# Single-head and multi-head attention with two gated expert feed-forward layers

A Trainium2 kernel in raw Bass, and a series of changes to it. Each change is traced through the code, then its result is given.

The kernel makes `ITERS` = 2 trips, each over two slots of 512 tokens that the sync engine loads into `xs` and `zs` and stores back to `t["out"]`. The tensor engine forms products from high and low halves with `prod3` and writes six rotating PSUM banks and two accumulators. The scalar engine or the vector engine writes the high half of a result, and the vector engine or GpSimd subtracts it to get the low half. Every engine runs its own stream, and the order between them comes from semaphores. A `Signal` turns a trip and a named step into a count: `full` says that a bank has been written, `read` that it has been emptied, and `take` waits for the earlier reads before a bank is filled again.

## The inputs

The reference program's inputs, by name, type and shape:

~~~text
x: float32 [32, 64, 128]
ctx_1024: float32 [32, 64, 128]
mask_BxS2_bf1: bool [32, 64]
L0_attn_Wq: float32 [128, 128]
L0_attn_bq: float32 [128]
L0_attn_Wk: float32 [128, 128]
L0_attn_bk: float32 [128]
L0_attn_Wv: float32 [128, 128]
L0_attn_bv: float32 [128]
L0_xattn_Wq: float32 [128, 128]
L0_xattn_bq: float32 [128]
L0_xattn_Wk: float32 [128, 128]
L0_xattn_bk: float32 [128]
L0_xattn_Wv: float32 [128, 128]
L0_xattn_bv: float32 [128]
L0_xattn_Wo: float32 [128, 128]
L0_xattn_bo: float32 [128]
L0_ffn_Wq: float32 [128, 128]
L0_ffn_bq: float32 [128]
L0_ffn_Wk: float32 [128, 128]
L0_ffn_bk: float32 [128]
L0_ffn_Wv: float32 [128, 128]
L0_ffn_bv: float32 [128]
L0_ffn_Wo: float32 [128, 128]
L0_ffn_bo: float32 [128]
L0_ffn_Wg: float32 [128, 8]
L0_ffn_bg: float32 [8]
L0_ffn_W1: float32 [8, 128, 512]
L0_ffn_b1: float32 [8, 512]
L0_ffn_W2: float32 [8, 512, 128]
L0_ffn_b2: float32 [8, 128]
L1_attn_w_qkv: float32 [128, 384]
L1_attn_b_qkv: float32 [384]
L1_attn_w_out: float32 [128, 128]
L1_attn_b_out: float32 [128]
L1_xattn_Wq: float32 [128, 128]
L1_xattn_bq: float32 [128]
L1_xattn_Wk: float32 [128, 128]
L1_xattn_bk: float32 [128]
L1_xattn_Wv: float32 [128, 128]
L1_xattn_bv: float32 [128]
L1_xattn_Wo: float32 [128, 128]
L1_xattn_bo: float32 [128]
L1_xattn_g0: float32 [128]
L1_xattn_b0: float32 [128]
L1_xattn_g1: float32 [128]
L1_xattn_b1: float32 [128]
L1_ffn_router_w: float32 [8, 128]
L1_ffn_w_gate: float32 [8, 256, 128]
L1_ffn_w_up: float32 [8, 256, 128]
L1_ffn_w_down: float32 [8, 128, 256]
~~~

## The kernel

This version passes the check below. Parts that the changes do not touch are left out, as marked.

~~~python
from contextlib import ExitStack
import concourse.bass as bass
from concourse import mybir
F32 = mybir.dt.float32
F16 = mybir.dt.float16
BF16 = mybir.dt.bfloat16
U8 = mybir.dt.uint8
ALU = mybir.AluOpType
ACT = mybir.ActivationFunctionType
AX = mybir.AxisListType.X
P = 128
D = 128
SEQ = 64
BATCH = 32
TOKENS = BATCH * SEQ
CHUNK = 512
TILES = CHUNK // P
SEQS = CHUNK // SEQ
SLOTS = 2
ITERS = TOKENS // (CHUNK * SLOTS)
HEADS = 16
HD = D // HEADS
PAIRS = HEADS // 2
GROUPS = 4
E = 8
D0 = 512 // P
F1 = 256 // P
BANKS = 6
VRING = 3
RING = 4
VSTEP = 188
VBACK = 60
VW = 32 + PAIRS * (VSTEP + 1)
EPS = 1e-5
MHA_SCALE = float(HD) ** -0.5
ONE_SCALE = (0.125, float(D) ** -0.5)
MASKED = -1e8
LINKS = 152
W_ONE = {(0, "q"): 0, (0, "k"): 1, (0, "v"): 2, (1, "q"): 3, (1, "k"): 4, (1, "v"): 5, (1, "o"): 6}
W_MHA = {(m, w): 7 + 4 * m + n for m in range(3) for n, w in enumerate("qkvo")}
NPROJ = 19
# ... lines 42 to 48 left out
NW = W_DN1 + E * F1 * D
R_ONE = {(0, "v"): 0, (1, "v"): 1, (1, "o"): 2}
R_MHA = {(m, w): 3 + 2 * m + n for m in range(3) for n, w in enumerate("vo")}
R_G0 = 9 * D
R_B2 = R_G0 + E
NR = R_B2 + D
C_ONE = {(0, "q"): 0, (0, "k"): 1, (1, "q"): 2, (1, "k"): 3}
C_MHA = {(m, w): 4 + 2 * m + n for m in range(3) for n, w in enumerate("qk")}
C_B1 = 10
C_PART = C_B1 + E * D0
NC = C_PART + 2
K_ID, K_PERM, K_CROSS, K_ROPE, K_SIGN = 0, 128, 256, 384, 448
K_IOTA = K_SIGN + 1
K_LN = K_IOTA + E
NK = K_LN + 4 * D
S_SEL, S_ONES, NS = 0, PAIRS * D, PAIRS * D + D
def row_of(h, i):
    p, j = h % 2, h // 2
    return 64 * (j // 4) + 32 * p + 4 * i + j % 4
def vcol_of(h, i):
    return 64 * (h % 2) + 8 * (h // 2) + i
def schedule():
    def tr(name):
        for s in range(SLOTS):
            yield ("bank", ("T", name, s))
            yield ("split", ("T", name, s))
# ... lines 75 to 127 left out
    def ffn(f):
        for s in range(SLOTS):
            yield ("bank", ("g", f, s))
        if f == 0:
            for s in range(SLOTS):
                yield ("bank", ("gt", s))
                yield ("bank", ("gb", s))
        inner = (D0, F1)[f]
        n = SLOTS * E * inner
        for i in range(n + FLAG):
            if i < n:
                yield ("bank", ("up", f, i))
                if f == 1:
                    yield ("bank", ("ga", f, i))
                yield ("ring", ("h", f, i))
            if i >= FLAG and (i - FLAG) % inner == 0:
                yield ("acc", ("y", f, (i - FLAG) // inner))
    yield from tr("c")
    yield from tr("x0")
    yield from single(0)
    yield from tr("x1")
    yield from mha(0)
    yield from tr("x2")
    yield from single(1)
    yield from tr("x3")
    yield from ffn(0)
    yield from tr("x4")
    yield from mha(1)
    yield from tr("x5")
    yield from mha(2)
    yield from tr("x6")
    yield from ffn(1)
FLAG = 3
class Signal:
    def __init__(self, sem, steps, inc=1):
        self.sem, self.steps, self.inc = sem, list(steps), inc
        self.at = {x: n for n, x in enumerate(self.steps)}
    def after(self, it, step):
        return it * (len(self.steps) * self.inc) + (self.at[step] + 1) * self.inc
def build(nc, t):
    plan = list(schedule())
    banks = [x for k, x in plan if k == "bank"]
    accs = [x for k, x in plan if k == "acc"]
    splits = [x for k, x in plan if k == "split"]
    rings = [x for k, x in plan if k == "ring"]
    bank_at = {x: n for n, x in enumerate(banks)}
    acc_at = {x: n for n, x in enumerate(accs)}
    ring_at = {x: n for n, x in enumerate(rings)}
    n_tiles = SLOTS * TILES
    lns = ["l0", "l1", "l2", "l3", "la", "lb", "l4", "l5"]
    links = [0]
    ctx = ExitStack()
    with ctx:
        def sb(name, shape, dt):
            return ctx.enter_context(nc.sbuf_tensor(name, shape, dt))
        def sem(name):
            return ctx.enter_context(nc.semaphore(name))
# ... lines 185 to 227 left out
        gtr = qh[:, :, 0]
        bank = [ctx.enter_context(nc.psum_tensor(f"bank{i}", [P, CHUNK], F32)) for i in range(BANKS)]
        acc = [ctx.enter_context(nc.psum_tensor(f"acc{i}", [P, CHUNK], F32)) for i in range(2)]
        kd = [nc.dram_tensor(f"k_scratch{s}", [P, GROUPS, CHUNK], F16, kind="Internal").ap() for s in range(SLOTS)]
        qd = [nc.dram_tensor(f"q_scratch{s}", [P, GROUPS, CHUNK], F16, kind="Internal").ap() for s in range(SLOTS)]
        stage = [kstack[:, s].rearrange("p v g u t -> p (v g u t)").bitcast(F32) for s in range(SLOTS)]
        SW = GROUPS * 4 * CHUNK // 2
        pieces = [(o, min(SW, NW - o)) for o in range(0, NW, SW)]
        consts_in = sem("consts_in")
        stage_in = [sem(f"stage_in{i}") for i in range(2)]
        rot_done, w_hi, w_lo = sem("rot_done"), sem("w_hi"), sem("w_lo")
        small_prep, pool_prep = sem("small_prep"), sem("pool_prep")
        dve_link = sem("dve_link")
        pool_cleared = sem("pool_cleared")
        aggr_turn = sem("aggr_turn")
        prep_link = sem("prep_link")
        pairs = lambda xs_: [(x, s) for x in xs_ for s in range(SLOTS)]
        chunk_in = [Signal(sem(f"chunk_in{s}"), ["in"], 64) for s in range(SLOTS)]
        stored = Signal(sem("stored"), range(SLOTS), 16)
        full = [Signal(sem(f"bank_full{b}"), banks[b::BANKS]) for b in range(BANKS)]
        read = [Signal(sem(f"bank_read{b}"), banks[b::BANKS]) for b in range(BANKS)]
        acc_full = [Signal(sem(f"acc_full{b}"), accs[b::2]) for b in range(2)]
        acc_read = [Signal(sem(f"acc_read{b}"), accs[b::2]) for b in range(2)]
        hi = Signal(sem("split_hi"), splits)
        from_sbuf = [x for x in splits if x[0] in ("p", "mo") or x[:2] in (("q", 0), ("k", 0), ("mk", 0))]
        lo = Signal(sem("split_lo"), from_sbuf)
        hidden = [r for r in rings if r[0] == "h"]
        r_hi = Signal(sem("ring_hi"), hidden)
        r_lo = Signal(sem("ring_lo"), rings)
        ends = {r: (("pv", r[1], r[2] // 2) if r[0] == "t" else ("y", r[1], r[2] // (D0, F1)[r[1]])) for r in rings
                if (r[0] == "t" and r[2] % 2 and r[3]) or (r[0] == "h" and (r[2] + 1) % (D0, F1)[r[1]] == 0)}
        r_used = Signal(sem("ring_used"), [r for r in rings if r not in ends])
        f32_ready = Signal(sem("f32_ready"), [(w_, 0, s) for s in range(SLOTS) for w_ in "qk"]
                           + [(k, m, s) for k, m in (("p", 0), ("mk", 0), ("mo", 0), ("p", 1), ("mo", 1), ("mo", 2)) for s in range(SLOTS)])
        smax = Signal(sem("softmax_max"), pairs(range(2)))
        sexp = Signal(sem("softmax_exp"), pairs(range(2)))
        kq_stored = {x: [Signal(sem(f"{x}_stored{s}"), range(3), 64) for s in range(SLOTS)] for x in "kq"}
        k_in = [Signal(sem(f"k_stacked{s}"), range(3), 64) for s in range(SLOTS)]
        q_in = [Signal(sem(f"q_stacked{s}"), range(3), 16) for s in range(SLOTS)]
        halves3 = [(m, h) for m in range(3) for h in range(n_tiles // 2)]
        max_split = Signal(sem("max_split"), [(m, i) for m in range(3) for i in range(n_tiles)])
# ... lines 269 to 278 left out
        block = ctx.enter_context(nc.Block())
        def wait(eng, it, sig, step):
            eng.wait_ge(sig.sem, sig.after(it, step))
        def ring_of(table, sigs, name):
            return sigs[table[name] % len(sigs)]
        def bank_of(name):
            return bank[bank_at[name] % BANKS]
        def acc_of(name):
            return acc[acc_at[name] % 2]
        def wait_full(eng, it, name):
            sig = ring_of(bank_at, full, name) if name in bank_at else ring_of(acc_at, acc_full, name)
            wait(eng, it, sig, name)
        def wait_read(eng, it, name):
            sig = ring_of(bank_at, read, name) if name in bank_at else ring_of(acc_at, acc_read, name)
            wait(eng, it, sig, name)
        def wait_lo(eng, it, name):
            if name in lo.at:
                wait(eng, it, lo, name)
            else:
                wait_read(eng, it, name)
        def wait_used(eng, it, ri):
            r = rings[ri]
            if r in ends:
                wait_full(eng, it, ends[r])
            else:
                wait(eng, it, r_used, r)
        def bank_read(name):
            return (ring_of(bank_at, read, name) if name in bank_at else ring_of(acc_at, acc_read, name)).sem
        def flat(buf, s):
            return buf[:, s].rearrange("p t d -> p (t d)")
        def tiled(ap, n=TILES):
            return ap.rearrange("p (t d) -> p t d", t=n)
        def spread(ap, n):
            return ap.unsqueeze(2).broadcast_to([ap.shape[0], ap.shape[1], n])
        def repeat(ap, n):
            return ap.unsqueeze(1).broadcast_to([ap.shape[0], n, ap.shape[1]])
        def v_dst(i, k, p):
            return vm[64 * p:64 * p + 64, i % VRING, k, :, 32 * p:32 * p + PAIRS * (VSTEP + 1)].rearrange(
                "q s (j w) -> q s j w", j=PAIRS)[:, :, :, 0:4 * HD:4]
        def v_src(name, p):
            return bank_of(name)[64 * p:64 * p + 64, 0:128].rearrange("q (s j i) -> q s j i", s=2, i=HD)
        single_dst = {"v": qstack, "q": qh, "k": kh, "p": kh, "o": oh}
        @block.sync
        def _(sp):
            zf = zs[:].rearrange("p s t d -> p (s t d)")
            yf = ys[:].rearrange("p s t d -> p (s t d)")
            sp.dma_start(kc[:], t["consts"]).then_inc(consts_in, 16)
            sp.dma_start(cb[:], t["col_bias"]).then_inc(consts_in, 16)
            sp.dma_start(r32[:].rearrange("p r c -> p (r c)")[:, 0:NS], t["consts16"]).then_inc(consts_in, 16)
            sp.dma_start(yf[:, 0:1024], t["row_bias"][:, 0:1024]).then_inc(consts_in, 16)
            sp.dma_start(zf[:, 0:NR - 1024], t["row_bias"][:, 1024:NR]).then_inc(consts_in, 16)
            for n, (o, c) in enumerate(pieces):
                if n >= 2:
                    sp.wait_ge(w_lo, n - 1)
                sp.dma_start(stage[n % 2][:, 0:c], t["weights"][:, o:o + c]).then_inc(stage_in[n % 2], 16)
            sp.wait_ge(small_prep, 1)
            with sp.Fori(0, ITERS) as it:
                sp.wait_ge(stored.sem, it * (16 * SLOTS))
                for s in range(SLOTS):
                    base = it * (SLOTS * CHUNK) + s * CHUNK
                    sp.dma_start(xs[:, s], t["x"][bass.ds(base, CHUNK), :].rearrange("(t p) d -> p t d", p=P)).then_inc(chunk_in[s].sem, 16)
                    sp.dma_start(zs[:, s], t["ctx"][bass.ds(base, CHUNK), :].rearrange("(t p) d -> p t d", p=P)).then_inc(chunk_in[s].sem, 16)
                    sp.dma_start(kmask8[:, s], t["mask_row"][:, bass.ds(base, CHUNK)].broadcast_to([P, CHUNK])).then_inc(chunk_in[s].sem, 16)
                    sp.dma_start(mk8[:, s], t["mask_cols"][:, bass.ds(it * (SLOTS * SEQS) + s * SEQS, SEQS)]).then_inc(chunk_in[s].sem, 16)
                for m in range(3):
                    for s in range(SLOTS):
                        for x, src, dst in (("k", kh, kd), ("q", qh, qd)):
                            wait_lo(sp, it, ("m" + x, m, s))
                            view = dst[s].rearrange("(ui a b) g t -> a b ui g t", a=2, b=2)
                            for a in range(2):
                                for b in range(2):
                                    sp.dma_start(view[a, b], src[:, s, a if x == "k" else b]).then_inc(kq_stored[x][s].sem, 16)
                        wait(sp, it, kq_stored["k"][s], m)
                        for u in range(4):
                            sp.dma_start(kstack[32 * u:32 * u + 32, s, u // 2, :, u % 2, :], kd[s][32 * u:32 * u + 32].rearrange("r g (s k) -> r (g s) k", k=SEQ)).then_inc(k_in[s].sem, 16)
                        wait(sp, it, kq_stored["q"][s], m)
                        sp.dma_start(qstack[:, s], qd[s]).then_inc(q_in[s].sem, 16)
                for s in range(SLOTS):
                    base = it * (SLOTS * CHUNK) + s * CHUNK
                    wait(sp, it, normed, ("l5", s))
                    sp.dma_start(t["out"][bass.ds(base, CHUNK), :].rearrange("(t p) d -> p t d", p=P), xs[:, s]).then_inc(stored.sem, 16)
            sp.wait_ge(stored.sem, 16 * SLOTS * ITERS)
        @block.tensor
        def _(pe):
            mm = nc.tensor.matmul
            def prod3(out, left, right, first=True, last=True, check=False):
                mm(out, left(0), right(0), start=first, stop=False, skip_group_check=check)
                mm(out, left(0), right(1), start=False, stop=False, skip_group_check=check)
                return mm(out, left(1), right(0), start=False, stop=last, skip_group_check=check)
            def weight(col, n=D):
                return lambda k: w[:, k, col:col + n]
            def cols(buf, s, a, n):
                return lambda k: buf[:, s, k, a:a + n]
            def take(it, name):
                sig = ring_of(bank_at, read, name) if name in bank_at else ring_of(acc_at, acc_read, name)
                pe.wait_ge(sig.sem, it * len(sig.steps) + sig.at[name])
                return bank_of(name) if name in bank_at else acc_of(name)
            def filled(ins, name):
                sig = ring_of(bank_at, full, name) if name in bank_at else ring_of(acc_at, acc_full, name)
                ins.then_inc(sig.sem, 1)
            def transposed(it, name, src, eye=K_ID):
                o = take(it, name)
                for i in range(TILES):
                    last = nc.tensor.transpose(o[:, i * P:(i + 1) * P], src[:, i, :], kc[:, eye:eye + P])
                filled(last, name)
            def token_major(it, name, src, s, col, bias, n=D):
                o = take(it, name)
                for i in range(TILES):
                    out = o[:, i * n:(i + 1) * n]
                    last = prod3(out, cols(src, s, i * P, P), weight(col, n), last=bias is None)
                    if bias is not None:
                        last = mm(out, ones_rows[:], rb[:, bias:bias + n], start=False, stop=True)
                filled(last, name)
            def feature_major(it, name, col, src, s):
                filled(prod3(take(it, name)[:], weight(col), lambda k: src[:, s, k]), name)
            def single(it, a, tname):
                for s in range(SLOTS):
                    wait_lo(pe, it, ("T", tname, s))
                    for x in "qk":
                        feature_major(it, (x, a, s), W_ONE[a, x] * D, xt, s)
                    token_major(it, ("v", a, s), xt, s, W_ONE[a, "v"] * D, R_ONE[a, "v"] * D)
                for s in range(SLOTS):
                    wait_lo(pe, it, ("k", a, s))
                    o = take(it, ("s", a, s))
                    for i in range(TILES):
                        last = prod3(o[:, i * P:(i + 1) * P], cols(qh, s, i * P, P), cols(kh, s, i * P, P))
                    filled(last, ("s", a, s))
                for s in range(SLOTS):
                    wait_lo(pe, it, ("p", a, s))
                    o = take(it, ("pt", a, s))[:].bitcast(F16)
                    for k in range(2):
# ... lines 410 to 413 left out
                for s in range(SLOTS):
                    wait_read(pe, it, ("pt", a, s))
                    o = take(it, ("o", a, s))
                    for i in range(TILES):
# ... lines 418 to 420 left out
                if a:
                    for s in range(SLOTS):
                        wait_lo(pe, it, ("o", a, s))
                        token_major(it, ("wo", a, s), oh, s, W_ONE[a, "o"] * D, R_ONE[a, "o"] * D)
            def mha(it, m, tname):
                src_kv = xt if m == 1 else ct
                for s in range(SLOTS):
                    wait_lo(pe, it, ("T", tname, s))
                    feature_major(it, ("mk", m, s), W_MHA[m, "k"] * D, src_kv, s)
                    feature_major(it, ("mq", m, s), W_MHA[m, "q"] * D, xt, s)
                def values_of(i):
                    s = i // TILES
                    src = kh if m == 2 else src_kv
                    if m == 2:
                        wait_lo(pe, it, ("mk", m, s))
                    o = take(it, ("mv", m, i))
                    for b in range(2):
# ... lines 438 to 444 left out
                def scores(i):
                    s = i // TILES
                    if i % TILES == 0:
                        wait(pe, it, k_in[s], m)
                        wait(pe, it, q_in[s], m)
                        if m == 0:
                            wait(pe, it, masks_ready, s)
                    for hb in range(2):
                        o = take(it, ("n", m, i, hb))
# ... lines 454 to 463 left out
                def maxima_t(i):
                    wait(pe, it, max_split, (m, i))
                    o = take(it, ("mt", m, i))[:].bitcast(BF16)
                    filled(nc.tensor.transpose(o[:, 0:P], mhl[:, i % 2, :], identb[:]), ("mt", m, i))
                def scores_t(i):
                    s = i // TILES
                    wait_read(pe, it, ("mt", m, i))
                    for b in range(2):
                        c0 = (i % TILES) * P + b * SEQ
# ... lines 473 to 479 left out
                def attend(i):
                    h = i // 2
                    name = ("pv", m, h)
                    if i % 2 == 0:
                        take(it, name)
                    wait_read(pe, it, ("mv", m, i))
                    o = acc_of(name)
                    for b in range(2):
                        r = ("t", m, i, b)
                        wait(pe, it, r_lo, r)
                        ri = ring_at[r] % RING
                        sq = 2 * (i % 2) + b
# ... lines 492 to 517 left out
                if m == 2:
                    for s in range(SLOTS):
                        wait(pe, it, f32_ready, ("mo", m, s))
                        transposed(it, ("ot", s), tiled(os_[:, s]), K_PERM)
                    for s in range(SLOTS):
# ... lines 523 to 527 left out
            def ffn(it, f, tname):
                for s in range(SLOTS):
                    wait_lo(pe, it, ("T", tname, s))
                    token_major(it, ("g", f, s), xt, s, W_G1 if f else W_G0, None if f else R_G0, E)
                if f == 0:
                    for s in range(SLOTS):
                        wait(pe, it, gate_stack, s)
                        o = take(it, ("gt", s))[:].bitcast(F16)
                        for i in range(TILES):
                            last = nc.tensor.transpose(o[:, i * P:(i + 1) * P], gstack[:, s, i, :], ident16[:])
                        filled(last, ("gt", s))
                        wait_read(pe, it, ("gt", s))
                        o = take(it, ("gb", s))
                        for i in range(TILES):
                            last = mm(o[:, i * P:(i + 1) * P], gtr[:, s, i * P:(i + 1) * P], b2[:], start=True, stop=True)
                        filled(last, ("gb", s))
                inner = (D0, F1)[f]
                n = SLOTS * E * inner
                up, down = (W_UP0, W_UP1)[f], (W_DN0, W_DN1)[f]
                for i in range(n + FLAG):
                    if i < n:
                        s, c = i // (E * inner), i % (E * inner)
                        if f == 1:
                            feature_major(it, ("ga", f, i), W_GA1 + c * D, xt, s)
                        feature_major(it, ("up", f, i), up + c * D, xt, s)
                    if i >= FLAG:
                        q = i - FLAG
                        c = q % (E * inner)
                        name = ("y", f, q // inner)
                        if q % inner == 0:
                            take(it, name)
                        o = acc_of(name)
                        wait(pe, it, r_lo, ("h", f, q))
                        ri = ring_at["h", f, q] % RING
                        for ti in range(TILES):
                            last = prod3(o[:, ti * P:(ti + 1) * P], lambda k: rhl[:, ri, k, ti * P:(ti + 1) * P], weight(down + c * D),
                                         first=q % inner == 0 and ti == 0, last=q % inner == inner - 1, check=True)
                        if q % inner == inner - 1:
                            filled(last, name)
                        else:
                            last.then_inc(r_used.sem, 1)
# ... lines 569 to 578 left out
                def input_t(name, src, after):
                    for s in range(SLOTS):
                        wait(pe, it, normed, (after, s))
                        transposed(it, ("T", name, s), src[:, s])
# ... lines 583 to 595 left out
        def _(act):
            go = nc.scalar.activation
            def split_hi(it, name, dst, bias=None, f32=None):
                if f32 is None:
                    wait_full(act, it, name)
                    f32 = bank_of(name)[:]
                if bias is None:
                    go(dst, f32, ACT.Copy).then_inc(hi.sem, 1)
                else:
                    go(dst, f32, ACT.Identity, bias=cb[:, bias:bias + 1]).then_inc(hi.sem, 1)
            def transposed_hi(it, name, dst):
                for s in range(SLOTS):
                    split_hi(it, ("T", name, s), dst[:, s, 0])
            def single(it, a):
# ... lines 610 to 626 left out
                for s in range(SLOTS):
                    name = ("pt", a, s)
                    wait_full(act, it, name)
                    go(qh[:, s].rearrange("p k t -> p (k t)"), bank_of(name)[:].bitcast(F16), ACT.Copy).then_inc(bank_read(name), 1)
                if a:
                    for s in range(SLOTS):
                        split_hi(it, ("o", a, s), oh[:, s, 0])
            def mha(it, m):
# ... lines 635 to 645 left out
                def place_v(i):
                    name = ("mv", m, i)
                    wait_full(act, it, name)
                    if i >= VRING:
                        wait_used(act, it, ring_at["t", m, i - VRING, 1])
                    for p in range(2):
                        last = go(v_dst(i, 0, p), v_src(name, p), ACT.Copy)
                    last.then_inc(v_hi.sem, 1)
                for i in range(VRING):
                    place_v(i)
                for i in range(n_tiles + 3):
                    if 1 <= i <= n_tiles:
# ... lines 658 to 660 left out
                        if q >= 2:
                            wait_full(act, it, ("t", m, q - 2, 1))
                        go(mt[:, q % 2, :], bank_of(name)[:].bitcast(BF16)[:, 0:P], ACT.Copy).then_inc(bank_read(name), 1)
                    if 2 <= i < n_tiles + 2:
                        for b in range(2):
# ... lines 666 to 673 left out
                            go(r32[:, ri % RING, :], bank_of(name)[:], ACT.Exp, scale=MHA_SCALE, **bias)
                            go(rhl[:, ri % RING, 0, :], bank_of(name)[:], ACT.Exp, scale=MHA_SCALE, **bias).then_inc(bank_read(name), 1)
                    if i >= 3 and i - 3 + VRING < n_tiles:
                        place_v(i - 3 + VRING)
# ... lines 678 to 690 left out
                else:
                    for s in range(SLOTS):
                        wait_full(act, it, ("ot", s))
                        go(flat(ys, s), bank_of(("ot", s))[:], ACT.Copy).then_inc(bank_read(("ot", s)), 1)
                    transposed_hi(it, "o", xt)
                    for s in range(SLOTS):
                        name = ("mw", m, s)
                        wait_full(act, it, name)
                        go(flat(ys, s), bank_of(name)[:], ACT.Gelu).then_inc(bank_read(name), 1)
                    nc.scalar.preload_act_table_set(EXP_LN)
            def ffn(it, f):
                for s in range(SLOTS):
                    wait(act, it, gate_in, (f, s))
                    if f == 0:
                        go(gw[:, s, 1], gw[:, s, 0], ACT.Exp).then_inc(gate_exp.sem, 1)
                    else:
                        go(gw[:, s, 2:4], gw[:, s, 0:2], ACT.Exp, scale=-1.0).then_inc(gate_exp.sem, 1)
                if f == 0:
                    for s in range(SLOTS):
                        name = ("gt", s)
                        wait_full(act, it, name)
                        go(gtr[:, s], bank_of(name)[:].bitcast(F16)[:, 0:CHUNK], ACT.Copy).then_inc(bank_read(name), 1)
                n = SLOTS * E * (D0, F1)[f]
                for i in range(n + 1):
                    if i < n:
                        ri = ring_at["h", f, i]
                        name = ("ga" if f else "up", f, i)
                        wait_full(act, it, name)
                        wait(act, it, r_lo, rings[ri - RING])
                        if f == 0:
                            c = C_B1 + i % (E * D0)
                            go(r32[:, ri % RING, :], bank_of(name)[:], ACT.Relu, bias=cb[:, c:c + 1]).then_inc(bank_read(name), 1)
                        else:
                            go(r32[:, ri % RING, :], bank_of(name)[:], ACT.Silu).then_inc(bank_read(name), 1)
                    if f == 1 and i >= 1:
                        ri = ring_at["h", f, i - 1]
                        wait_read(act, it, ("up", f, i - 1))
                        wait_used(act, it, ri - RING)
                        go(rhl[:, ri % RING, 0, :], r32[:, ri % RING, :], ACT.Copy).then_inc(r_hi.sem, 1)
# ... lines 730 to 752 left out
        def _(dve):
            v = nc.vector
            def link(it, ins):
                links[0] += 1
                ins.then_inc(dve_link, 1)
                dve.wait_ge(dve_link, it * LINKS + links[0])
            def split_lo(it, name, dst, bias=None, f32=None):
                wait(dve, it, hi, name)
                if f32 is not None:
                    v.tensor_tensor(dst[:, 1], f32, dst[:, 0], ALU.subtract).then_inc(lo.sem, 1)
                elif bias is None:
                    v.tensor_tensor(dst[:, 1], bank_of(name)[:], dst[:, 0], ALU.subtract).then_inc(bank_read(name), 1)
                else:
                    v.scalar_tensor_tensor(dst[:, 1], bank_of(name)[:], cb[:, bias:bias + 1], dst[:, 0], ALU.add, ALU.subtract).then_inc(bank_read(name), 1)
            def transposed_lo(it, name, dst):
                for s in range(SLOTS):
                    split_lo(it, ("T", name, s), dst[:, s])
            def norm_stats(it, name, s, src):
                for i in range(TILES):
                    last = v.bn_stats(stats[:, s, i, :], src[:, s, i, :])
                link(it, last)
                dve.sem_inc(aggr_turn, 1)
                for i in range(TILES):
                    last = v.bn_aggr(mv[:, s, i, :], stats[:, s, i, :])
                link(it, last)
                v.tensor_scalar(ve[:, s, :], mv[:, s, :, 1], EPS, None, ALU.add).then_inc(variance.sem, 1)
            def norm_apply(it, name, s, src, dst, affine=None):
                wait(dve, it, rstd_done, (name, s))
                for i in range(TILES):
                    last = v.tensor_scalar(dst[:, s, i, :], src[:, s, i, :], mv[:, s, i, 0:1], rstd[:, s, i:i + 1], ALU.subtract, ALU.mult)
                if affine is not None:
                    c = K_LN + affine * D
                    link(it, last)
                    link(it, v.tensor_tensor(dst[:, s], dst[:, s], repeat(kc[:, c:c + D], TILES), ALU.mult))
                    last = v.tensor_tensor(dst[:, s], dst[:, s], repeat(kc[:, c + D:c + 2 * D], TILES), ALU.add)
                last.then_inc(normed.sem, 1)
            def residual_norm(it, name, step, res):
                for s in range(SLOTS):
                    wait_full(dve, it, (*step, s))
                    sem_ = bank_read((*step, s))
                    v.tensor_tensor(flat(ys, s), bank_of((*step, s))[:], flat(res, s), ALU.add).then_inc(sem_, 1)
                    wait_read(dve, it, (*step, s))
                    norm_stats(it, name, s, ys)
                for s in range(SLOTS):
                    norm_apply(it, name, s, ys, xs)
            def single(it, a):
                for s in range(SLOTS):
                    if a == 0:
                        for x, dst in (("q", qs), ("k", os_)):
                            wait_full(dve, it, (x, 0, s))
                            c = C_ONE[0, x]
                            v.scalar_tensor_tensor(tiled(dst[:, s], SEQS), tiled(bank_of((x, 0, s))[:], SEQS), cb[:, c:c + 1],
                                                   repeat(kc[:, K_ROPE:K_ROPE + SEQ], SEQS), ALU.add, ALU.mult).then_inc(bank_read((x, 0, s)), 1)
                            wait_read(dve, it, (x, 0, s))
                            dve.sem_inc(f32_ready.sem, 1)
# ... lines 808 to 813 left out
                for s in range(SLOTS):
                    name = ("s", a, s)
                    wait_full(dve, it, name)
                    if a == 0:
                        wait_lo(dve, it, ("k", a, s))
                    v.tensor_tensor(tiled(os_[:, s]), tiled(bank_of(name)[:]), repeat(kc[:, K_CROSS:K_CROSS + P], TILES), ALU.add).then_inc(bank_read(name), 1)
                    wait_read(dve, it, name)
                    link(it, v.reduce_max(sm[:, s, 0, :], tiled(os_[:, s]), AX))
# ... lines 822 to 830 left out
                else:
                    for s in range(SLOTS):
                        split_lo(it, ("o", a, s), oh[:, s])
                    for s in range(SLOTS):
                        name = ("wo", a, s)
                        wait_full(dve, it, name)
                        v.tensor_tensor(flat(zs, s), bank_of(name)[:], flat(xs, s), ALU.add).then_inc(bank_read(name), 1)
                        wait_read(dve, it, name)
                        dve.sem_inc(normed.sem, 1)
# ... lines 840 to 848 left out
            def mha(it, m):
                for s in range(SLOTS):
                    if m == 0:
                        name = ("mk", 0, s)
                        wait_full(dve, it, name)
                        c = C_MHA[0, "k"]
                        v.scalar_tensor_tensor(qs[:, s], bank_of(name)[:], cb[:, c:c + 1], kmask8[:, s], ALU.add, ALU.mult).then_inc(bank_read(name), 1)
                        wait_read(dve, it, name)
                        dve.sem_inc(f32_ready.sem, 1)
# ... lines 858 to 861 left out
                def place_v(i):
                    name = ("mv", m, i)
                    wait(dve, it, v_hi, (m, i))
                    for p in range(2):
                        last = v.tensor_tensor(v_dst(i, 1, p), v_src(name, p), v_dst(i, 0, p), ALU.subtract)
                    last.then_inc(bank_read(name), 1)
                def maxima(i):
                    s, ti = i // TILES, i % TILES
                    for hb in range(2):
                        name = ("n", m, i, hb)
                        wait_full(dve, it, name)
                        v.reduce_max(mx[:, s, ti, 8 * hb:8 * hb + 8], tiled(bank_of(name)[:], 8), AX).then_inc(bank_read(name), 1)
                    wait_read(dve, it, ("n", m, i, 1))
                    if i >= 2:
# ... lines 876 to 880 left out
                for i in range(n_tiles + 3):
# ... lines 882 to 885 left out
                    if i >= 3 and (i - 3) % 2 == 1:
# ... lines 887 to 890 left out
                        v.tensor_tensor(os_[0:64, s, c:c + 256], o[0:64, 0:256], rden[0:64, h % 2, :], ALU.mult)
                        v.tensor_tensor(os_[64:128, s, c:c + 256], o[64:128, 256:512], rden[64:128, h % 2, :], ALU.mult).then_inc(bank_read(name), 1)
                        if h % 2 == 1:
                            wait_read(dve, it, name)
# ... lines 895 to 920 left out
            def gates_dense(it, s):
# ... lines 922 to 924 left out
                link(it, v.reduce_max(gm[:, s, 0], lg, AX))
                v.tensor_tensor(gw[:, s, 0], lg, spread(gm[:, s, 0], E), ALU.subtract).then_inc(bank_read(name), 1)
                wait_read(dve, it, name)
                dve.sem_inc(gate_in.sem, 1)
# ... lines 929 to 936 left out
            def gates_top2(it, s):
# ... lines 938 to 943 left out
                def first_of(vals, top, c, onehot):
                    link(it, tt(onehot, vals, spread(top, E), ALU.is_equal))
                    link(it, stt(tmp, onehot, -float(E), iota, ALU.mult, ALU.add))
                    link(it, v.tensor_reduce(c, tmp, AX, ALU.min))
                    link(it, tt(onehot, tmp, spread(c, E), ALU.is_equal))
                def within(top, t_, keep):
                    link(it, tt(tmp, ab, spread(top, E), ALU.max))
                    link(it, stt(keep, tmp, 0.02, t_, ALU.mult, ALU.is_ge))
                v.tensor_copy(lg, bank_of(name)[:, 0:TILES * E].rearrange("p (t e) -> p t e", e=E)).then_inc(bank_read(name), 1)
                wait_read(dve, it, name)
                link(it, v.reduce_max(m1, lg, AX))
# ... lines 955 to 974 left out
            def ffn(it, f):
                for s in range(SLOTS):
                    (gates_dense, gates_top2)[f](it, s)
                if f == 0:
                    for s in range(SLOTS):
                        name = ("gb", s)
                        wait_full(dve, it, name)
                        v.tensor_tensor(flat(ys, s), bank_of(name)[:], flat(zs, s), ALU.add).then_inc(bank_read(name), 1)
                        wait_read(dve, it, name)
                        link(it, v.tensor_tensor(flat(ys, s), flat(ys, s), flat(xs, s), ALU.add))
                inner = (D0, F1)[f]
                n = SLOTS * E * inner
                for i in range(n + FLAG):
                    if i < n:
                        ri = ring_at["h", f, i]
                        f32, slot = r32[:, ri % RING, :], ri % RING
                        if f == 0:
                            wait_read(dve, it, ("up", f, i))
                            wait_used(dve, it, ri - RING)
                            v.tensor_copy(rhl[:, slot, 0, :], f32).then_inc(r_hi.sem, 1)
                        else:
                            wait_read(dve, it, ("ga", f, i))
                            wait_full(dve, it, ("up", f, i))
                            v.tensor_tensor(f32, bank_of(("up", f, i))[:], f32, ALU.mult).then_inc(bank_read(("up", f, i)), 1)
                    if i >= FLAG and (i - FLAG) % inner == inner - 1:
                        e = (i - FLAG) // inner
                        s, e = e // E, e % E
                        name = ("y", f, (i - FLAG) // inner)
                        wait_full(dve, it, name)
                        src = xs if f and e == 0 else ys
                        for ti in range(TILES):
                            last = v.scalar_tensor_tensor(ys[:, s, ti, :], acc_of(name)[:, ti * P:(ti + 1) * P], gates[:, s, ti, e:e + 1],
                                                          src[:, s, ti, :], ALU.mult, ALU.add)
                        last.then_inc(bank_read(name), 1)
                        wait_read(dve, it, name)
                        if e == E - 1:
                            norm_stats(it, ("l2", "l5")[f], s, ys)
                for s in range(SLOTS):
                    norm_apply(it, ("l2", "l5")[f], s, ys, xs)
            it = 0
            zf = zs[:].rearrange("p s t d -> p (s t d)")
            yf = ys[:].rearrange("p s t d -> p (s t d)")
            first_links = prep_link
            prep_count = [0]
            def after(ins):
                prep_count[0] += 1
                ins.then_inc(first_links, 1)
                dve.wait_ge(first_links, prep_count[0])
            dve.wait_ge(consts_in, 80)
            c16 = r32[:].rearrange("p r c -> p (r c)")
            v.tensor_copy(ident16[:], kc[:, K_ID:K_ID + P])
            v.tensor_copy(identb[:], kc[:, K_ID:K_ID + P])
            v.tensor_copy(negsel[:].rearrange("p j c -> p (j c)"), c16[:, S_SEL:S_SEL + PAIRS * P])
            v.tensor_copy(ones_rows[:], c16[:, S_ONES:S_ONES + P])
            v.memset(half[:], -0.5)
            v.tensor_copy(rb[:, 0:1024], yf[:, 0:1024])
            v.tensor_copy(rb[:, 1024:R_B2], zf[:, 0:R_B2 - 1024])
            after(v.tensor_copy(b2[:], zf[:, R_B2 - 1024:NR - 1024]))
# ... lines 1033 to 1069 left out
        def _(pool):
            g = nc.gpsimd
            def norms(it, name):
                for s in range(SLOTS):
                    wait(pool, it, variance, (name, s))
                    g.tensor_tensor(rstd[:, s, :], ve[:, s, :], half[:], ALU.pow).then_inc(rstd_done.sem, 1)
            def part_lo(it, r):
                ri = ring_at[r] % RING
                if r[0] == "t":
                    wait_read(pool, it, r)
                else:
                    wait(pool, it, r_hi, r)
                g.tensor_tensor(rhl[:, ri, 1, :], r32[:, ri, :], rhl[:, ri, 0, :], ALU.subtract).then_inc(r_lo.sem, 1)
            def mha(it, m):
                for i in range(n_tiles):
                    for b in range(2):
                        part_lo(it, ("t", m, i, b))
            def ffn(it, f):
                for i in range(SLOTS * E * (D0, F1)[f]):
                    part_lo(it, ("h", f, i))
            last = g.memset(vm[:].rearrange("p a k s c -> p (a k s c)"), 0.0)
            last = g.memset(mhl[:].rearrange("p a c -> p (a c)"), 0.0)
            last.then_inc(pool_cleared, 1)
            pool.wait_ge(pool_cleared, 1)
            for p in range(2):
                for h in range(VRING):
                    for sq in range(2):
                        for vp in range(2):
                            c = 64 + 32 * p + vp * (4 * VSTEP - VBACK - 64)
                            row = vm[64 * p:64 * p + 64, h, 0, sq, c:c + 4 * (VSTEP + 1)].rearrange("q (g w) -> q g w", g=4)
                            last = g.memset(row[:, :, 0:4 * HD:4], 1.0)
                last.then_inc(pool_cleared, 1)
                pool.wait_ge(pool_cleared, 2 + p)
            pool.wait_ge(w_lo, len(pieces))
            g.memset(kstack[:].rearrange("p s v g u t -> p (s v g u t)"), 0.0).then_inc(pool_prep, 1)
            with pool.Fori(0, ITERS) as it:
                norms(it, "l0")
                mha(it, 0)
                norms(it, "l1")
                ffn(it, 0)
                norms(it, "l2")
                mha(it, 1)
                norms(it, "l3")
                mha(it, 2)
                norms(it, "la")
                norms(it, "lb")
                norms(it, "l4")
                ffn(it, 1)
                norms(it, "l5")
EXP_LN = "natural_log_exp_and_others"
# ... lines 1120 to 1183 left out
def kernel(**inputs):
# ... lines 1185 to 1189 left out
    for name, a in _arrays(inputs).items():
        a = _np.ascontiguousarray(a)
        arrays["in_" + name] = a
        t[name] = nc.dram_tensor("in_" + name, a.shape, mybir.dt.from_np(a.dtype), kind="ExternalInput").ap()
    t["out"] = nc.dram_tensor("out", (TOKENS, D), F32, kind="ExternalOutput").ap()
# ... lines 1195 to 1198 left out
~~~

## The check

Each version is built for the chip and then run in the instruction-level simulator with its race detector on. The run must end, and the outputs must be finite and agree with the reference within bounds. A version can fail by a data race (a PSUM bank conflict among them), a semaphore race, a deadlock, NaN or inf, wrong values, a read of memory that it has not written, or a refusal by the build. The simulator fills memory that was never written with NaN and refuses most reads of bytes that still belong to an earlier tile.

## Change 1, to the kernel above

~~~diff
--- before.py
+++ after.py
@@ -159,11 +159,13 @@
     yield from ffn(1)
 FLAG = 3
 class Signal:
-    def __init__(self, sem, steps, inc=1):
-        self.sem, self.steps, self.inc = sem, list(steps), inc
+    def __init__(self, sem, steps, inc=1, base=0):
+        self.sem, self.steps, self.inc, self.base = sem, list(steps), inc, base
         self.at = {x: n for n, x in enumerate(self.steps)}
     def after(self, it, step):
-        return it * (len(self.steps) * self.inc) + (self.at[step] + 1) * self.inc
+        return it * (len(self.steps) * self.inc) + (self.base + (self.at[step] + 1) * self.inc)
+    def before(self, it, step):
+        return it * (len(self.steps) * self.inc) + (self.base + self.at[step] * self.inc)
 def build(nc, t):
     plan = list(schedule())
     banks = [x for k, x in plan if k == "bank"]
@@ -243,11 +245,11 @@
         prep_link = sem("prep_link")
         pairs = lambda xs_: [(x, s) for x in xs_ for s in range(SLOTS)]
         chunk_in = [Signal(sem(f"chunk_in{s}"), ["in"], 64) for s in range(SLOTS)]
-        stored = Signal(sem("stored"), range(SLOTS), 16)
+        stored = Signal(sem("stored"), range(SLOTS), 16, base=1)
         full = [Signal(sem(f"bank_full{b}"), banks[b::BANKS]) for b in range(BANKS)]
-        read = [Signal(sem(f"bank_read{b}"), banks[b::BANKS]) for b in range(BANKS)]
+        read = [Signal(sem(f"bank_read{b}"), banks[b::BANKS], base=1) for b in range(BANKS)]
         acc_full = [Signal(sem(f"acc_full{b}"), accs[b::2]) for b in range(2)]
-        acc_read = [Signal(sem(f"acc_read{b}"), accs[b::2]) for b in range(2)]
+        acc_read = [Signal(sem(f"acc_read{b}"), accs[b::2], base=1) for b in range(2)]
         hi = Signal(sem("split_hi"), splits)
         from_sbuf = [x for x in splits if x[0] in ("p", "mo") or x[:2] in (("q", 0), ("k", 0), ("mk", 0))]
         lo = Signal(sem("split_lo"), from_sbuf)
@@ -331,9 +333,10 @@
                 if n >= 2:
                     sp.wait_ge(w_lo, n - 1)
                 sp.dma_start(stage[n % 2][:, 0:c], t["weights"][:, o:o + c]).then_inc(stage_in[n % 2], 16)
+            sp.sem_inc(stored.sem, 1)
             sp.wait_ge(small_prep, 1)
             with sp.Fori(0, ITERS) as it:
-                sp.wait_ge(stored.sem, it * (16 * SLOTS))
+                sp.wait_ge(stored.sem, stored.before(it, 0))
                 for s in range(SLOTS):
                     base = it * (SLOTS * CHUNK) + s * CHUNK
                     sp.dma_start(xs[:, s], t["x"][bass.ds(base, CHUNK), :].rearrange("(t p) d -> p t d", p=P)).then_inc(chunk_in[s].sem, 16)
@@ -371,7 +374,7 @@
                 return lambda k: buf[:, s, k, a:a + n]
             def take(it, name):
                 sig = ring_of(bank_at, read, name) if name in bank_at else ring_of(acc_at, acc_read, name)
-                pe.wait_ge(sig.sem, it * len(sig.steps) + sig.at[name])
+                pe.wait_ge(sig.sem, sig.before(it, name))
                 return bank_of(name) if name in bank_at else acc_of(name)
             def filled(ins, name):
                 sig = ring_of(bank_at, full, name) if name in bank_at else ring_of(acc_at, acc_full, name)
@@ -1011,7 +1014,8 @@
                             norm_stats(it, ("l2", "l5")[f], s, ys)
                 for s in range(SLOTS):
                     norm_apply(it, ("l2", "l5")[f], s, ys, xs)
-            it = 0
+            for sig in read + acc_read:
+                dve.sem_inc(sig.sem, 1)
             zf = zs[:].rearrange("p s t d -> p (s t d)")
             yf = ys[:].rearrange("p s t d -> p (s t d)")
             first_links = prep_link
~~~

The change gives `Signal` a `base` offset and a `before` method, sets `base=1` on `stored`, `read` and `acc_read`, adds one starting increment to each of their semaphores, and rewrites the waits in `take` and at the loop top. Two things are to be checked: whether the closing wait on `stored.sem` covers the full count of the last store, and whether each first `take` threshold is reached.

`sp.sem_inc(stored.sem, 1)` runs once before the loop, and each store adds 16. `ITERS` is 2048 // (512 * 2) = 2 and `SLOTS` is 2, so four stores add 64 and the final count is 65. At the loop top of the second trip `stored.before(it, 0)` is 32 + 1 = 33, so both stores of the first trip have landed there. The two stores of the second trip then lift the count to 49 and to 65. The closing line still reads `sp.wait_ge(stored.sem, 16 * SLOTS * ITERS)`, which is 64.

The Trainium skill's page "DMA: Bandwidth & Descriptors" states that a DMA runs on up to 16 engines that finish independently, and that only the full 16 counts mean that all data has landed. Here 33 + 31 = 64 satisfies the wait with one of the last 32 counts missing, so part of `xs` may still be on its way to `t["out"]`.

The first `take` of each ring asks for 0 + 1 + 0 = 1, which the loop over `read + acc_read` supplies. The closing wait on `stored.sem` is a semaphore race.

Verdict: it fails with a semaphore race.

Result: the version failed with a semaphore race.

~~~text
SemaphoreRace: SP (I-11108) waits for semaphore $114 stored >= 64, which can be met part-way through SP (I-236) (incremented it to 49), SP (I-240) (incremented it to 65): on hardware the wait may pass before all of it has landed.
~~~

## Change 2, to the kernel above

~~~diff
--- before.py
+++ after.py
@@ -159,11 +159,13 @@
     yield from ffn(1)
 FLAG = 3
 class Signal:
-    def __init__(self, sem, steps, inc=1):
-        self.sem, self.steps, self.inc = sem, list(steps), inc
+    def __init__(self, sem, steps, inc=1, base=0):
+        self.sem, self.steps, self.inc, self.base = sem, list(steps), inc, base
         self.at = {x: n for n, x in enumerate(self.steps)}
     def after(self, it, step):
-        return it * (len(self.steps) * self.inc) + (self.at[step] + 1) * self.inc
+        return it * (len(self.steps) * self.inc) + (self.base + (self.at[step] + 1) * self.inc)
+    def before(self, it, step):
+        return it * (len(self.steps) * self.inc) + (self.base + self.at[step] * self.inc)
 def build(nc, t):
     plan = list(schedule())
     banks = [x for k, x in plan if k == "bank"]
@@ -243,11 +245,11 @@
         prep_link = sem("prep_link")
         pairs = lambda xs_: [(x, s) for x in xs_ for s in range(SLOTS)]
         chunk_in = [Signal(sem(f"chunk_in{s}"), ["in"], 64) for s in range(SLOTS)]
-        stored = Signal(sem("stored"), range(SLOTS), 16)
+        stored = Signal(sem("stored"), range(SLOTS), 16, base=1)
         full = [Signal(sem(f"bank_full{b}"), banks[b::BANKS]) for b in range(BANKS)]
-        read = [Signal(sem(f"bank_read{b}"), banks[b::BANKS]) for b in range(BANKS)]
+        read = [Signal(sem(f"bank_read{b}"), banks[b::BANKS], base=1) for b in range(BANKS)]
         acc_full = [Signal(sem(f"acc_full{b}"), accs[b::2]) for b in range(2)]
-        acc_read = [Signal(sem(f"acc_read{b}"), accs[b::2]) for b in range(2)]
+        acc_read = [Signal(sem(f"acc_read{b}"), accs[b::2], base=1) for b in range(2)]
         hi = Signal(sem("split_hi"), splits)
         from_sbuf = [x for x in splits if x[0] in ("p", "mo") or x[:2] in (("q", 0), ("k", 0), ("mk", 0))]
         lo = Signal(sem("split_lo"), from_sbuf)
@@ -331,9 +333,10 @@
                 if n >= 2:
                     sp.wait_ge(w_lo, n - 1)
                 sp.dma_start(stage[n % 2][:, 0:c], t["weights"][:, o:o + c]).then_inc(stage_in[n % 2], 16)
+            sp.sem_inc(stored.sem, 1)
             sp.wait_ge(small_prep, 1)
             with sp.Fori(0, ITERS) as it:
-                sp.wait_ge(stored.sem, it * (16 * SLOTS))
+                sp.wait_ge(stored.sem, stored.before(it, 0))
                 for s in range(SLOTS):
                     base = it * (SLOTS * CHUNK) + s * CHUNK
                     sp.dma_start(xs[:, s], t["x"][bass.ds(base, CHUNK), :].rearrange("(t p) d -> p t d", p=P)).then_inc(chunk_in[s].sem, 16)
@@ -357,7 +360,7 @@
                     base = it * (SLOTS * CHUNK) + s * CHUNK
                     wait(sp, it, normed, ("l5", s))
                     sp.dma_start(t["out"][bass.ds(base, CHUNK), :].rearrange("(t p) d -> p t d", p=P), xs[:, s]).then_inc(stored.sem, 16)
-            sp.wait_ge(stored.sem, 16 * SLOTS * ITERS)
+            sp.wait_ge(stored.sem, stored.before(ITERS, 0))
         @block.tensor
         def _(pe):
             mm = nc.tensor.matmul
@@ -371,7 +374,7 @@
                 return lambda k: buf[:, s, k, a:a + n]
             def take(it, name):
                 sig = ring_of(bank_at, read, name) if name in bank_at else ring_of(acc_at, acc_read, name)
-                pe.wait_ge(sig.sem, it * len(sig.steps) + sig.at[name])
+                pe.wait_ge(sig.sem, sig.before(it, name))
                 return bank_of(name) if name in bank_at else acc_of(name)
             def filled(ins, name):
                 sig = ring_of(bank_at, full, name) if name in bank_at else ring_of(acc_at, acc_full, name)
@@ -1011,7 +1014,8 @@
                             norm_stats(it, ("l2", "l5")[f], s, ys)
                 for s in range(SLOTS):
                     norm_apply(it, ("l2", "l5")[f], s, ys, xs)
-            it = 0
+            for sig in read + acc_read:
+                dve.sem_inc(sig.sem, 1)
             zf = zs[:].rearrange("p s t d -> p (s t d)")
             yf = ys[:].rearrange("p s t d -> p (s t d)")
             first_links = prep_link
~~~

The change adds `base` and `before` to `Signal`, starts `stored`, `read` and `acc_read` at one through `sem_inc`, and computes the waits in `take`, at the loop top and at the end from `before`. Two things are to be checked: whether every semaphore declared with `base=1` receives exactly one starting increment, and whether `stored.before(ITERS, 0)` equals the total that `stored.sem` reaches after all stores.

`read` holds `BANKS` = 6 signals and `acc_read` holds 2, and `for sig in read + acc_read:` adds 1 to each of the eight. That loop stands in the vector engine's straight-line code ahead of `dve.wait_ge(consts_in, 80)`, so it waits for nothing. `stored` gets its 1 from `sp.sem_inc(stored.sem, 1)`, outside `Fori`. A step at position n has `before` = `it` * len + 1 + n, which is the starting count plus exactly the reads of the earlier steps; `after`, used by `wait_read`, is one higher and includes the step's own read. A first `take` needs 1. A read follows a fill and a fill follows `take`, so only the starting increment can meet it. On these nine semaphores every threshold and every count has moved up by the same 1.

`ITERS` and `SLOTS` are both 2, so four stores of 16 bring `stored.sem` to 1 + 64 = 65. `stored.before(ITERS, 0)` is 2 * 32 + (1 + 0) = 65. At the loop top the thresholds are 1 and 33, and 33 needs all 32 counts of the first trip's two stores. No threshold can be met with part of a store outstanding, and each one is reached.

Verdict: it passes the check.

Result: the version passed the check.

## Change 3, on top of change 2

~~~diff
--- before.py
+++ after.py
@@ -333,10 +333,9 @@
                 if n >= 2:
                     sp.wait_ge(w_lo, n - 1)
                 sp.dma_start(stage[n % 2][:, 0:c], t["weights"][:, o:o + c]).then_inc(stage_in[n % 2], 16)
-            sp.sem_inc(stored.sem, 1)
             sp.wait_ge(small_prep, 1)
             with sp.Fori(0, ITERS) as it:
-                sp.wait_ge(stored.sem, stored.before(it, 0))
+                sp.wait_ge(stored.sem, it * (16 * SLOTS))
                 for s in range(SLOTS):
                     base = it * (SLOTS * CHUNK) + s * CHUNK
                     sp.dma_start(xs[:, s], t["x"][bass.ds(base, CHUNK), :].rearrange("(t p) d -> p t d", p=P)).then_inc(chunk_in[s].sem, 16)
~~~

The change removes the starting `sem_inc` on `stored.sem` and lets the wait at the loop top use `it * (16 * SLOTS)`, while `stored` keeps `base=1`. Two things are to be checked: whether the loop-top wait holds the loads into `xs` until the previous iteration's stores have landed, and whether `stored.sem` reaches the value `stored.before(ITERS, 0)` of the closing wait.

The loads into `xs` follow `sp.wait_ge(stored.sem, it * (16 * SLOTS))`. In the first trip the threshold is 0 and nothing has been stored. In the second it is 32. With the starting increment gone, the count comes from the two stores of the first trip alone, 16 each, so 32 is met only when every count of both has arrived. The loop-top wait holds the loads back correctly.

The closing wait still uses `stored.before(ITERS, 0)`. `stored` keeps `base=1`, so the value is 2 * (2 * 16) + (1 + 0 * 16) = 65. The semaphore starts at 0, and the store line runs `SLOTS` = 2 times in each of `ITERS` = 2 trips, adding 4 * 16 = 64. The vector engine's starting loop covers `read + acc_read`, which does not contain `stored`.

After the last store has landed, the count stands at 64 and the sync engine waits for 65. The stores that raise this count are on its own stream, in a loop that has already ended ahead of the wait. Nothing is left to supply the missing 1, and the stream never finishes: a deadlock.

Verdict: it deadlocks.

Result: the version deadlocked.

~~~text
DeadlockException: Deadlock detected!
simulate(): machine quiescent with 5 timeline(s) still parked — deadlock:
  The program has branches, so an instruction said to be still to come may never run.
  Core 0: SP is stuck at I-11105 (UnconditionalBranch, just after kernel.py:361): stored (Sem114) is 64 and must be >= 65. Everything found on this core that adds to it has run; SP I-237 (DMACopy, kernel.py:361) is the last in program order.
  Core 0: DVE is stuck at I-11115 (EventSemaphore): barrier_Pool_Activation_PE_DVE_SP_release (Sem97) is 0 and must be >= 1. PL I-11120 (EventSemaphore) would add 4, but comes 1 instruction after I-11119, where PL is stuck.
[cut]
~~~

## Change 4, on top of change 2

~~~diff
--- before.py
+++ after.py
@@ -1014,8 +1014,7 @@
                             norm_stats(it, ("l2", "l5")[f], s, ys)
                 for s in range(SLOTS):
                     norm_apply(it, ("l2", "l5")[f], s, ys, xs)
-            for sig in read + acc_read:
-                dve.sem_inc(sig.sem, 1)
+            it = 0
             zf = zs[:].rearrange("p s t d -> p (s t d)")
             yf = ys[:].rearrange("p s t d -> p (s t d)")
             first_links = prep_link
~~~

The change replaces the vector engine's starting increments of the `read` and `acc_read` semaphores with the assignment `it = 0`, and leaves `base=1` on those signals. Two things are to be checked: whether the first `take` of each bank and accumulator waits for a count that its semaphore can reach, and whether each `wait_read` threshold matches the increments made up to that step.

`schedule` begins with `yield from tr("c")`, so `("T", "c", 0)` is the first entry of `banks`, at position 0 of bank 0. `transposed` calls `take` before any transpose, and `sig.before(it, name)` is 0 + (1 + 0 * 1) = 1. The semaphore `bank_read0` starts at 0. Its first increment is attached to the subtraction in `split_lo`, behind `wait(dve, it, hi, name)`. The `hi` count comes from `split_hi` on the scalar engine, behind `wait_full`, which needs `bank_full0` at 1. That count comes from `filled` after the transposes, which stand behind the `take`.

So the tensor engine waits for a read of bank 0, the vector engine for the high half, and the scalar engine for the bank to be filled, with all three counts at 0. The circle is closed.

The `wait_read` thresholds hold a second fault: for a ring's first step `after` gives 2, while one read has been counted. It would be met later, because a read needs a filled bank and the first `take` already prevents the first fill. The kernel deadlocks.

Verdict: it deadlocks.

Result: the version deadlocked.

~~~text
DeadlockException: Deadlock detected!
simulate(): machine quiescent with 17 timeline(s) still parked — deadlock:
  Core 0: ACT waits for PE, PE waits for ACT.
  The program has branches, so an instruction said to be still to come may never run.
  Core 0: ACT is stuck at I-6318 (Activation, kernel.py:606): bank_full0 (Sem115) is 0 and must be >= 1. PE I-267 (Matmult, kernel.py:385) would add 1, but comes 3 instructions after I-264, where PE is stuck; 57 more instructions would add to it.
  Core 0: PE 
~~~
